# A change to a kernel

A Trainium2 kernel in raw Bass. Each change is traced through the code before it is run; then its result is given, and at the end why.

## The inputs

From the reference program:

~~~python
kernel_name = 'mk_sandwich_d1_jaxref_r4_9a8496'
~~~

The reference program's inputs, by name, type and shape:

~~~text
L0_attn_u: float32 [2, 2048, 256]
L0_attn_in_proj_w: float32 [1024, 256]
L0_attn_out_proj_w: float32 [256, 512]
L0_attn_fwd_conv_w: float32 [512, 1, 4]
L0_attn_fwd_conv_b: float32 [512]
L0_attn_fwd_x_proj_w: float32 [96, 512]
L0_attn_fwd_dt_w: float32 [512, 64]
L0_attn_fwd_dt_b: float32 [512]
L0_attn_fwd_A_log: float32 [512, 16]
L0_attn_fwd_D: float32 [512]
L0_attn_bwd_conv_w: float32 [512, 1, 4]
L0_attn_bwd_conv_b: float32 [512]
L0_attn_bwd_x_proj_w: float32 [96, 512]
L0_attn_bwd_dt_w: float32 [512, 64]
L0_attn_bwd_dt_b: float32 [512]
L0_attn_bwd_A_log: float32 [512, 16]
L0_attn_bwd_D: float32 [512]
L0_ffn_ln1_g: float32 [256]
L0_ffn_ln1_b: float32 [256]
L0_ffn_Wqkv: float32 [256, 768]
L0_ffn_Wproj: float32 [256, 256]
L0_ffn_ln2_g: float32 [256]
L0_ffn_ln2_b: float32 [256]
L0_ffn_Wgate: float32 [256, 8]
L0_ffn_W1: float32 [8, 256, 1024]
L0_ffn_b1: float32 [8, 1024]
L0_ffn_W2: float32 [8, 1024, 256]
L0_ffn_b2: float32 [8, 256]
~~~

## The kernel

This version passes the check below. Parts that the changes do not touch are left out, as marked.

~~~python
from contextlib import ExitStack
import concourse.bass as bass
from concourse import mybir
ACT = mybir.ActivationFunctionType
ALU = mybir.AluOpType
AX_X = mybir.AxisListType.X
F32 = mybir.dt.float32
BF16 = mybir.dt.bfloat16
I32 = mybir.dt.int32
U32 = mybir.dt.uint32
P = 128
B, L, D = 2, 2048, 256
NTOK = B * L
DI = 512
DT = DI // P
NS = 16
TAPS = 4
HALO = TAPS - 1
RANK = 64
C = 512
NC = L // C
JT = C // P
# ... lines 23 to 29 left out
EXP_AND_LN = "natural_log_exp_and_others"
class Stage:
# ... lines 32 to 50 left out
    def sems(self, *names):
        made = [self.memory.enter_context(self.nc.semaphore(f"{self.name}_{n}")) for n in names]
        self.used += made
        return made
# ... lines 55 to 58 left out
def make_constants(nc, st):
    k = {
# ... lines 61 to 66 left out
        "passed": st.sems("passed")[0],
    }
    with Stage(nc, "const") as s:
        (filled, shaped) = s.sems("filled", "shaped")
# ... lines 71 to 88 left out
def hold(eng, k):
    eng.sem_inc(k["passed"], 1)
# ... lines 91 to 94 left out
def project_inputs(nc, k, u, in_wT, xin, sz):
    with Stage(nc, "proj") as s:
# ... lines 97 to 105 left out
        zeros = s.sb("zeros", [P, DT, HALO])
# ... lines 107 to 109 left out
        loaded_x = s.pool_dma_sems("loaded_x0", "loaded_x1")
        stored_x = s.sems("stored_x0", "stored_x1")
        stored_z = s.sems("stored_z0", "stored_z1")
        (loaded_w, stats_done, mv_done, log_done, rstd_done, xn_done, turned, h_act, h_dve,
         x_mm, z_mm, x_out, z_out, zeroed, pads) = s.sems(
            "loaded_w", "stats_done", "mv_done", "log_done", "rstd_done", "xn_done", "turned",
            "h_act", "h_dve", "x_mm", "z_mm", "x_out", "z_out", "zeroed", "pads")
        xview, xinv, szv = tok_view(u), ch_view(xin), tok_view(sz)
        block = s.block()
        @block.sync
        def _(sp):
            sp.dma_start(w[:, :, :], in_wT.rearrange("(k p) m -> p k m", p=P)).then_inc(loaded_w, 16)
            sp.wait_ge(zeroed, 1)
            for b in range(B):
                sp.dma_start(xinv[b, :, :, 0:HALO], zeros[:, :, :]).then_inc(pads, 16)
                sp.dma_start(xinv[b, :, :, HALO + L:], zeros[:, :, :]).then_inc(pads, 16)
            with sp.Fori(0, B) as b:
                for c in range(NC):
                    t = b * NC + c
                    sp.wait_ge(x_out, t * DT + DT + 2 * DT)
                    sp.dma_start(xinv[b, :, :, HALO + c * C:HALO + c * C + C], out_x[c % 2][:, :, :]
# ... lines 131 to 138 left out
        def _(pool):
            pool.memset(zeros[:, :, :], 0.0).then_inc(zeroed, 1)
            with pool.Fori(0, B) as b:
                for c in range(NC):
# ... lines 143 to 145 left out
                    pool.dma_start(xt[c % 2][:, :, :], xview[b, c]).then_inc(loaded_x[c % 2], 16)
        @block.vector
        def _(dve):
            dve.sem_inc(xn_done, 2)
            dve.sem_inc(x_out, 2 * DT)
            dve.sem_inc(stored_x[0], 16)
            dve.sem_inc(stored_x[1], 16)
            with dve.Fori(0, B) as b:
                for c in range(NC):
                    t = b * NC + c
                    x = xt[c % 2]
                    dve.wait_ge(loaded_x[c % 2], b * (NC // 2) * 16 + c // 2 * 16 + 16)
# ... lines 158 to 178 left out
        def _(act):
            act.sem_inc(z_out, 2 * DT)
            act.sem_inc(stored_z[0], 16)
            act.sem_inc(stored_z[1], 16)
            with act.Fori(0, B) as b:
                for c in range(NC):
                    t = b * NC + c
                    act.preload_act_table_set(EXP_AND_LN)
                    act.wait_ge(mv_done, t + 1)
                    act.activation(rstd[:, :], mv[:, :, 1], ACT.Ln, bias=k["eps"][:, :]).then_inc(log_done, 1)
                    act.wait_ge(log_done, t + 1)
                    act.activation(rstd[:, :], rstd[:, :], ACT.Exp, scale=-0.5).then_inc(rstd_done, 1)
                    act.wait_ge(turned, t * KD + 1 + 2)
                    act.activation(hT[:, 0, :], turn[0][:, :], ACT.Copy).then_inc(h_act, 1)
                    act.wait_ge(stored_z[c % 2], b * (NC // 2) * 16 + c // 2 * 16 + 16)
                    for m in range(DT):
                        act.wait_ge(z_mm, t * DT + m + 1)
                        act.activation(out_z[c % 2][:, m, :], mmz[m % 2][:, :], ACT.Silu).then_inc(z_out, 1)
        @block.tensor
        def _(pe):
            pe.sem_inc(turned, 2)
            pe.wait_ge(loaded_w, 16)
            with pe.Fori(0, B) as b:
                for c in range(NC):
                    t = b * NC + c
                    pe.wait_ge(xn_done, t + 3)
                    for q in range(KD):
                        for j in range(JT):
                            last = pe.transpose(turn[q][:, j * P:(j + 1) * P], xn[:, j, q * P:(q + 1) * P],
                                                k["ident"][:, :])
                        last.then_inc(turned, 1)
                    pe.wait_ge(h_act, t + 1)
                    pe.wait_ge(h_dve, t + 1)
                    for m in range(DT):
                        pe.wait_ge(x_out, t * DT + m + 1 + 2 * DT - 2)
                        for q in range(KD):
                            last = pe.matmul(mmx[m % 2][:, :], w[:, q, m * P:(m + 1) * P], hT[:, q, :],
                                             start=q == 0, stop=q == KD - 1)
                        last.then_inc(x_mm, 1)
                        pe.wait_ge(z_out, t * DT + m + 1 + 2 * DT - 2)
                        for q in range(KD):
                            last = pe.matmul(mmz[m % 2][:, :], hT[:, q, m * P:(m + 1) * P], w[:, q, DI:],
                                             start=q == 0, stop=q == KD - 1)
                        last.then_inc(z_mm, 1)
def scan_channels(nc, k, xin, y, convw, convb, xpw_dt, xpw_bc, dtw, dtb, alog, dskip):
    with Stage(nc, "scan") as s:
        W = DT * C
        xw = [s.sb(f"xw{i}", [P, DT, C + HALO]) for i in range(2)]
        diag = s.sb("diag", [P, 2, DT, TAPS, P])
        ddiag = s.sb("ddiag", [P, 2, DT, P])
        cw = s.sb("cw", [P, 2, DT, TAPS])
        cb = s.sb("cb", [P, 2, DT])
        db = s.sb("db", [P, 2, DT])
        dk = s.sb("dk", [P, 2, DT])
        an = s.sb("an", [P, 2, DT, NS])
        wdt = s.sb("wdt", [P, 2, DT, RANK])
        wbc = s.sb("wbc", [P, 2, DT, 96])
        wrk = s.sb("wrk", [RANK, 2, DI])
        pick = s.sb("pick", [96, 2, NS, P], BF16)
        xc = [s.sb(f"xc{i}", [P, DT, C]) for i in range(2)]
        dt = [s.sb(f"dt{i}", [P, DT, C]) for i in range(2)]
        dtx = [s.sb(f"dtx{i}", [P, DT, C]) for i in range(2)]
        ee = s.sb("ee", [P, DT, C])
        uu = s.sb("uu", [P, DT, C])
        rk = s.sb("rk", [RANK, C])
        bc = s.sb("bc", [96, C])
        bc_r = s.sb("bc_r", [96, C])
        bc_m = s.sb("bc_m", [96, C], BF16)
        split = [s.sb(f"split{i}", [96, C], BF16) for i in range(2)]
        dA = [s.sb(f"dA{i}", [P, DT, C]) for i in range(2)]
        dBx = [s.sb(f"dBx{i}", [P, DT, C]) for i in range(2)]
        hh = [s.sb(f"hh{i}", [P, DT, C]) for i in range(2)]
        hC = [s.sb(f"hC{i}", [P, DT, C]) for i in range(2)]
        cs = [s.sb(f"cs{i}", [P, C]) for i in range(2)]
        ysb = s.sb("ysb", [P, JT, DI])
        state = s.sb("state", [P, 2, NS, DT])
        acc = s.ps("acc", [P, JT, DI])
        bps = s.ps("bps", [P, C])
        cps = s.ps("cps", [P, C])
        fr = [s.ps(f"fr{i}", [P, C]) for i in range(2)]
# ... lines 259 to 270 stand in the diff
        UNITS = B * NC * 2
        def all_units(eng, body):
            with eng.Fori(0, B) as b:
                with eng.Fori(0, NC) as c:
                    for d in range(2):
                        body(b, c, d, (b * NC + c) * 2 + d)
        @block.sync
        def _(sp):
            for dst, src in ((cw[:, :, :, :], convw), (cb[:, :, :], convb), (db[:, :, :], dtb), (dk[:, :, :], dskip),
                             (an[:, :, :, :], alog), (wdt[:, :, :, :], xpw_dt), (wbc[:, :, :, :], xpw_bc),
# ... lines 281 to 293 stand in the diff
            for part in range(3):
                pool.wait_ge(picks, part + 1)
                rows = pick[:, :, :, :].rearrange("r w n p -> r (w n) p")
                pool.affine_select(out=rows, in_=rows, compare_op=ALU.not_equal, fill=1.0, base=-32 * part,
                                   pattern=[[-1, 2 * NS], [0, P]], channel_multiplier=1).then_inc(picks, 1)
            pool.sem_inc(hc_ok, 2)
            pool.sem_inc(saved, 2)
            with pool.Fori(0, B) as b:
                pool.wait_ge(saved, b * (2 * NC * NS) + 2)
                hold(pool, k)
                pool.memset(state[:, :, :, :], 0.0).then_inc(zeroed, 1)
                pool.wait_ge(zeroed, b + 1)
                hold(pool, k)
                with pool.Fori(0, NC) as c:
                    for d in range(2):
                        s0 = ((b * NC + c) * 2 + d) * NS
                        for n in range(NS):
                            pool.wait_ge(h_ok, s0 + n + 3)
                            pool.wait_ge(c_copied, s0 + n + 1)
                            pool.wait_ge(acc_ok, s0 + n + 1)
                            hold(pool, k)
                            last = C - 1 if d == 0 else 0
                            pool.tensor_copy(state[:, d, n, :], hh[n % 2][:, :, last]).then_inc(saved, 1)
                            pool.tensor_tensor(hC[n % 2][:, :, :], hh[n % 2][:, :, :],
                                               cs[n % 2][:, :].unsqueeze(1).broadcast_to([P, DT, C]),
                                               ALU.mult).then_inc(hc_ok, 1)
# ... lines 320 to 332 stand in the diff
                if m == 0:
                    act.wait_ge(s_ok, f)
                act.wait_ge(dt_mm, f * DT + m + 1)
                act.activation(ee[:, m, :], fr[m % 2][:, :], ACT.Abs, bias=db[:, d, m:m + 1])
                act.activation(dt[d][:, m, :], fr[m % 2][:, :], ACT.Relu, bias=db[:, d, m:m + 1]
                               ).then_inc(dt_relu, 1)
# ... lines 339 to 371 stand in the diff
            def unit(b, c, d, f):
# ... lines 373 to 402 stand in the diff
            act.wait_ge(y_stored, 16 * (UNITS + 2))
        @block.vector
        def _(dve):
            dve.wait_ge(loaded_w, 16 * NW)
            dve.sem_inc(y_stored, 16)
            dve.sem_inc(h_ok, 2)
            dve.tensor_scalar(an[:, :, :, :], an[:, :, :, :], 80.0, None, ALU.min).then_inc(a_raw, 1)
            for d in range(2):
                for m in range(DT):
                    for j in range(TAPS):
                        dve.tensor_scalar(diag[:, d, m, j, :], k["ident"][:, :], cw[:, d, m, j:j + 1], None, ALU.mult)
                    dve.tensor_scalar(ddiag[:, d, m, :], k["ident"][:, :], dk[:, d, m:m + 1], None, ALU.mult)
            dve.memset(acc[:, :, :], 0.0).then_inc(diags, 1)
            dve.wait_ge(a_raw, 2)
            dve.tensor_scalar(an[:, :, :, :], an[:, :, :, :], -1.0, None, ALU.mult).then_inc(a_ready, 1)
            def front_split(d, f):
                dve.wait_ge(bc_out, f + 1)
                sp = split[d]
                dve.tensor_copy(sp[:, :], bc[:, :]).then_inc(bc_h, 1)
                dve.wait_ge(bc_h, f + 1)
                dve.tensor_tensor(bc_r[:, :], bc[:, :], sp[:, :], ALU.subtract).then_inc(bc_r1, 1)
                dve.wait_ge(bc_r1, f + 1)
                dve.tensor_copy(sp[32:64, :], bc_r[32:64, :])
                dve.tensor_copy(bc_m[64:96, :], bc_r[64:96, :]).then_inc(bc_m1, 1)
                dve.wait_ge(bc_m1, f + 1)
                dve.tensor_tensor(sp[64:96, :], bc_r[64:96, :], bc_m[64:96, :], ALU.subtract).then_inc(bc_ok, 1)
            def front_one_plus(f):
                dve.wait_ge(e_ok, f + 1)
                dve.tensor_scalar(uu[:, :, :], ee[:, :, :], 1.0, None, ALU.add).then_inc(u_ok, 1)
                dve.wait_ge(u_ok, f + 1)
                dve.scalar_tensor_tensor(out=ee[:, :, :], in0=uu[:, :, :], scalar=-1.0, in1=ee[:, :, :],
# ... lines 434 to 443 stand in the diff
                front_split(d, f)
                front_one_plus(f)
                front_softplus(d, f)
            front_all(0, 0)
            dve.wait_ge(front_ok, 1)
            def inject(d, s0, n):
                dve.wait_ge(h_ok, s0 + n + 1)
                dve.wait_ge(b_mm, s0 + n + 1)
                dve.tensor_tensor(dBx[n % 2][:, :, :], dtx[d][:, :, :],
                                  bps[:, :].unsqueeze(1).broadcast_to([P, DT, C]), ALU.mult).then_inc(dbx_ok, 1)
            def scan(d, s0, n):
                dve.wait_ge(dbx_ok, s0 + n + 1)
                dve.wait_ge(da_ok, s0 + n + 1)
                dve.wait_ge(saved, s0 + n + 1)
                dve.wait_ge(hc_ok, s0 + n + 1)
                r = slice(None) if d == 0 else slice(None, None, -1)
                for m in range(DT):
                    last = dve.tensor_tensor_scan(hh[n % 2][:, m, r], dA[n % 2][:, m, r], dBx[n % 2][:, m, r],
                                                  state[:, d, n, m:m + 1], ALU.mult, ALU.add)
                last.then_inc(h_ok, 1)
            def unit(b, c, d, f):
                s0, o, g = f * NS, 1 - d, f + 1
                dve.wait_ge(zeroed, b + 1)
                for n in range(NS):
                    if n + 1 < NS:
                        inject(d, s0, n + 1)
# ... lines 470 to 511 stand in the diff
                    pe.wait_ge(rk_out, f + 1)
                if m >= 2:
# ... lines 514 to 524 stand in the diff
                pe.wait_ge(c_copied, s0 + n)
                pe.matmul(cps[:, :], pick[:, 1, n, :], split[d][:, :], start=True, stop=True).then_inc(c_mm, 1)
            def add(s0, n):
                pe.wait_ge(hc_ok, s0 + n + 3)
                for j in range(JT):
                    for m in range(DT):
                        last = pe.matmul(acc[:, j, m * P:(m + 1) * P], hC[n % 2][:, m, j * P:(j + 1) * P],
# ... lines 532 to 537 stand in the diff
                    if n + 2 < NS:
                        rows(d, s0, n + 2)
                    else:
# ... lines 541 to 562 stand in the diff
            rows(0, 0, 1)
            all_units(pe, unit)
def scan_layouts(i):
    import numpy as np
    def both(name, lay):
        return np.ascontiguousarray(np.stack([lay(np.asarray(i[f"{d}_{name}"])) for d in ("fwd", "bwd")], 1))
    def vec(a):
        return a.reshape(DT, P).T
    def rows(a):
        return a.T.reshape(DT, P, -1).transpose(1, 0, 2)
    return {
        "convw": both("conv_w", lambda a: rows(a[:, 0, :].T)),
        "convb": both("conv_b", vec),
        "xpw_dt": both("x_proj_w", lambda a: rows(a[:RANK])),
        "xpw_bc": both("x_proj_w", lambda a: rows(np.concatenate([a[RANK:]] * 3))),
        "dtw": both("dt_w", lambda a: a.T),
        "dtb": both("dt_b", vec),
        "alog": both("A_log", lambda a: rows(a.T)),
        "dskip": both("D", vec),
    }
def mix_and_qkv(nc, k, y, sz, u, out_wT, g1, b1, wqkv, rope, x1, xf, qk, va):
    with Stage(nc, "mix") as s:
        yf = [s.sb(f"yf{i}", [P, JT, DI]) for i in range(2)]
        yb = [s.sb(f"yb{i}", [P, JT, DI]) for i in range(2)]
        z = [s.sb(f"z{i}", [P, JT, DI]) for i in range(2)]
        ut = [s.sb(f"ut{i}", [P, JT, D]) for i in range(2)]
        tab = s.sb("tab", [P, 2, NC, JT, 2, HD // 2])
        gated = s.sb("gated", [P, JT, DI])
        gT = s.sb("gT", [P, DT, C])
        wo = s.sb("wo", [P, DT, D])
        wq = s.sb("wq", [P, KD, 3 * D])
        gb = s.sb("gb", [P, 2, D])
        stats = s.sb("stats", [P, 3, JT, 6])
        mv = s.sb("mv", [P, 3, JT, 2])
        rstd = s.sb("rstd", [P, 3, JT])
        x1t = s.sb("x1t", [P, JT, D])
        xft = s.sb("xft", [P, JT, D])
        ht = s.sb("ht", [P, JT, D])
        hT = s.sb("hT", [P, KD, C])
        rc = [s.sb(f"rc{i}", [P, 2, 2, H, HD // 2]) for i in range(2)]
        rs = [s.sb(f"rs{i}", [P, 2, 2, H, HD // 2]) for i in range(2)]
        rot = [s.sb(f"rot{i}", [P, 2, H, HD]) for i in range(2)]
        rest = [s.sb(f"rest{i}", [P, 2, H, HD]) for i in range(2)]
        parts = s.sb("parts", [P, JT, 2, H, 6, HD], BF16)
        vt = [s.sb(f"vt{i}", [P, JT, H, HD + 1]) for i in range(2)]
        heads = [s.sb(f"heads{i}", [STACK, 4, 2, C], BF16) for i in range(2)]
        turn = [s.ps(f"turn{i}", [P, C]) for i in range(2)]
        po = s.ps("po", [P, JT, D])
        pqk = s.ps("pqk", [P, 2, 2, H, HD // 2])
        pv = s.ps("pv", [P, D])
        ph = [s.ps(f"ph{i}", [STACK, 2, C], BF16) for i in range(2)]
        loaded = s.sems("loaded0", "loaded1")
        stored_v = s.pool_dma_sems("stored_v0", "stored_v1")
        stored_h = s.pool_dma_sems("stored_h0", "stored_h1")
        (loaded_w, summed, gated_ok, g_turned, g_out, o_mm, st_ok, mv_ok, log_ok, rstd_ok, n_ok, x1_ok, h_ok,
         h_turned, h_out, qk_mm, v_mm, rc_ok, rot_ok, hi_ok, rest_ok, mid_ok, lo_ok, spread, v_out, hd_turned,
         hd_out_a, hd_out_d, ones_ok, x1_read) = s.sems(
            "loaded_w", "summed", "gated_ok", "g_turned", "g_out", "o_mm", "st_ok", "mv_ok", "log_ok", "rstd_ok",
            "n_ok", "x1_ok", "h_ok", "h_turned", "h_out", "qk_mm", "v_mm", "rc_ok", "rot_ok", "hi_ok", "rest_ok",
            "mid_ok", "lo_ok", "spread", "v_out", "hd_turned", "hd_out_a", "hd_out_d", "ones_ok", "x1_read")
        stored_x1, stored_xf = s.pool_dma_sems("stored_x1", "stored_xf")
        NW = 6
        HB = NC // 2
        szv, uv, x1v, xfv = tok_view(sz), tok_view(u), tok_view(x1), tok_view(xf)
        vav = tok_view(va)
        block = s.block()
        def chunks(eng, body):
            with eng.Fori(0, B) as b:
                for c in range(NC):
                    body(b, c, b * NC + c)
        @block.sync
        def _(sp):
            for dst, src in ((wo[:, :, :], out_wT.rearrange("(k p) m -> p k m", p=P)),
                             (wq[:, :, :], wqkv.rearrange("(k p) m -> p k m", p=P)),
                             (gb[:, 0, :], g1.broadcast_to([P, D])), (gb[:, 1, :], b1.broadcast_to([P, D])),
                             (tab[:, 0, :, :, :, :], rope[0]), (tab[:, 1, :, :, :, :], rope[1])):
                sp.dma_start(dst, src).then_inc(loaded_w, 16)
            def load(b, c, t):
# ... lines 641 to 649 left out
        def _(pool):
            for i in range(2):
                pool.memset(vt[i][:, :, :, HD:], 1.0).then_inc(ones_ok, 1)
            pool.sem_inc(gated_ok, 2)
# ... lines 654 to 691 left out
        def _(dve):
            dve.wait_ge(loaded_w, 16 * NW)
            dve.sem_inc(x1_read, 2)
            def normalize(dst, src, which, t, n):
                for j in range(JT):
                    last = dve.bn_stats(stats[:, which, j, :], src[:, j, :])
# ... lines 698 to 700 left out
                for j in range(JT):
                    last = dve.bn_aggr(mv[:, which, j, :], stats[:, which, j, :])
                last.then_inc(mv_ok, 1)
                dve.wait_ge(rstd_ok, n + 1)
                for j in range(JT):
                    last = dve.tensor_scalar(dst[:, j, :], src[:, j, :], mv[:, which, j, 0:1],
                                             rstd[:, which, j:j + 1], ALU.subtract, ALU.mult)
                last.then_inc(n_ok, 1)
                dve.wait_ge(n_ok, n + 1)
            def chunk(b, c, t):
                i, nth = c % 2, b * HB + c // 2
                dve.wait_ge(loaded[i], nth * 64 + 64)
                dve.tensor_tensor(yf[i][:, :, :], yf[i][:, :, :], yb[i][:, :, :], ALU.add).then_inc(summed, 1)
# ... lines 714 to 716 left out
                dve.tensor_tensor(x1t[:, :, :], x1t[:, :, :], ut[i][:, :, :], ALU.add).then_inc(x1_ok, 1)
                dve.wait_ge(x1_ok, t + 1)
                dve.sem_inc(x1_read, 1)
# ... lines 720 to 723 left out
                dve.tensor_tensor(ht[:, :, :], ht[:, :, :], gb[:, 0:1, :].broadcast_to([P, JT, D]), ALU.mult
                                  ).then_inc(h_ok, 1)
                dve.wait_ge(h_ok, t * 2 + 1)
                dve.tensor_tensor(ht[:, :, :], ht[:, :, :], gb[:, 1:2, :].broadcast_to([P, JT, D]), ALU.add
                                  ).then_inc(h_ok, 1)
                for j in range(JT):
# ... lines 730 to 732 left out
                    for dst, which in ((co, 0), (si, 1)):
                        last = dve.tensor_tensor(
                            dst[:, :, :, :, :].rearrange("p w f h e -> p w (f h) e"),
                            pqk[:, :, :, :, :].rearrange("p w f h e -> p w (f h) e"),
                            tab[:, which, c, j, :, :].unsqueeze(2).broadcast_to([P, 2, 2 * H, HD // 2]), ALU.mult)
# ... lines 738 to 741 left out
                    dve.tensor_tensor(r[:, :, :, HD // 2:], si[:, :, 0, :, :], co[:, :, 1, :, :], ALU.add
# ... lines 743 to 756 left out
        def _(act):
            act.wait_ge(ones_ok, 2)
            def rstd_of(which, n):
                act.wait_ge(mv_ok, n + 1)
                act.activation(rstd[:, which, :], mv[:, which, :, 1], ACT.Ln, bias=k["eps"][:, :]).then_inc(log_ok, 1)
                act.wait_ge(log_ok, n + 1)
                act.activation(rstd[:, which, :], rstd[:, which, :], ACT.Exp, scale=-0.5).then_inc(rstd_ok, 1)
            def chunk(b, c, t):
# ... lines 765 to 769 left out
                for which in range(3):
                    rstd_of(which, t * 3 + which)
# ... lines 772 to 794 left out
            act.preload_act_table_set(EXP_AND_LN)
            chunks(act, chunk)
        @block.tensor
        def _(pe):
            pe.wait_ge(loaded_w, 16 * NW)
            def chunk(b, c, t):
# ... lines 801 to 816 left out
                pe.wait_ge(h_ok, t * 2 + 2)
# ... lines 818 to 858 left out
def attend(nc, k, qk, va, pick_heads, attnT):
# ... lines 860 to 876 left out
    with Stage(nc, "attend") as s:
# ... lines 878 to 898 left out
        loaded = s.sems("loaded0", "loaded1")
        (loaded_v, loaded_pick, mx_ok, ones_ok, filled, v_ok, s1_mm, s1_read, m_ok, hi_ok, mr_ok, mid_ok, lo_ok, m_turned,
         m_rows, m_in, s2_mm, s2_read, pv_ok, pv_out, added, lden_ok, rden_ok, out_ok) = s.sems(
# ... lines 902 to 968 left out
        def _(dve):
            dve.memset(mx[:, :, :], -3.0e38).then_inc(mx_ok, 1)
            dve.sem_inc(s1_read, 2)
# ... lines 972 to 1020 left out
        def _(act):
            act.sem_inc(s2_read, 2)
            act.preload_act_table_set(EXP_AND_LN)
            act.wait_ge(filled, 4)
            def evacuate(i, n, nth, qc):
                act.wait_ge(pv_ok, n * NQ + (ends[qc] + 1) // 2)
                act.wait_ge(added, nth * NC)
                act.activation(sums[i][:, qc, :], pv[:, :], ACT.Copy).then_inc(pv_out, 1)
            def invert(nth, qc):
                v = nth * NC + qc
                act.wait_ge(added, v + 1)
                act.activation(lden[:, :], px[32:64, :], ACT.Ln).then_inc(lden_ok, 1)
# ... lines 1033 to 1035 left out
            def head(b, hp, i, n, nth):
                for st, (qc, quad, half) in enumerate(second):
# ... lines 1038 to 1052 left out
                    if st - 2 in ends:
                        evacuate(i, n, nth, ends.index(st - 2))
                    if i == 1 and st - 1 in ADD_AT:
                        invert(nth, ADD_AT[st - 1])
                evacuate(i, n, nth, NC - 1)
# ... lines 1058 to 1061 left out
        def _(pe):
            pe.sem_inc(s2_mm, N2)
# ... lines 1064 to 1066 left out
            def maxima(n1, i1, nth1, st, which=slice(None)):
                for j, (t, c) in list(enumerate(first[st]))[which]:
# ... lines 1069 to 1101 left out
            def values(n, i, st):
# ... lines 1103 to 1107 left out
                for g in range(QUAD):
                    last = pe.matmul(pv[32 * g:32 * g + 32, :], vs[i][:, quad * QUAD + g, :], buf[:, g, :],
                                     start=quad == 0, stop=quad == qc, skip_group_check=True)
                last.then_inc(pv_ok, 1)
            def add(nth, qc):
# ... lines 1113 to 1123 left out
            def head(b, hp, i, n, nth):
                pe.wait_ge(v_ok, n + 1)
                for st in range(N2):
# ... lines 1127 to 1138 left out
                    if i == 1 and st in ADD_AT:
                        add(nth, ADD_AT[st])
                begin(n + 1, 1 - i)
                values(n, i, N2 - 1)
                if i == 1:
                    add(nth, NC - 1)
# ... lines 1145 to 1153 left out
def route(nc, k, attnT, xf, wproj, g2, b2, wgate, expert_iota, x3, exp_in, slots, gates):
    with Stage(nc, "route") as s:
# ... lines 1156 to 1190 left out
        loaded = s.sems("loaded0", "loaded1")
        sent = s.pool_dma_sems("sent0", "sent1")
        (stored_x3,) = s.pool_dma_sems("stored_x3")
        (loaded_w, tri0, tri_ok, base_ok, o_mm, x3_ok, st_ok, mv_ok, log_ok, rstd_ok, n_ok, h_ok,
         h_turned, h_out_a, h_out_d, g_mm, max_ok, sub_ok, ex_ok, sum_ok, rec_ok, gt_ok, top_ok, topi_ok,
         chosen_ok, hot_ok, mask_ok, c_mm, rank_ok, prod_ok, place_ok, over_ok, based, slot_ok, send_ok) = s.sems(
            "loaded_w", "tri0", "tri_ok", "base_ok", "o_mm", "x3_ok", "st_ok", "mv_ok", "log_ok",
            "rstd_ok", "n_ok", "h_ok", "h_turned", "h_out_a", "h_out_d", "g_mm", "max_ok", "sub_ok", "ex_ok",
            "sum_ok", "rec_ok", "gt_ok", "top_ok", "topi_ok", "chosen_ok", "hot_ok", "mask_ok", "c_mm", "rank_ok",
# ... lines 1200 to 1244 left out
        def _(dve):
            dve.wait_ge(loaded_w, 16 * NW)
            dve.memset(base[:, :], 0.0).then_inc(base_ok, 1)
            dve.sem_inc(x3_ok, 2)
            def chunk(b, c, t, i, nth):
# ... lines 1250 to 1252 left out
                dve.tensor_tensor(x3t[:, :, :], po[:, :, :], xt[i][:, :, :], ALU.add).then_inc(x3_ok, 1)
# ... lines 1254 to 1269 left out
                dve.tensor_tensor(h[:, :, :], h[:, :, :], gb[:, 0:1, :].broadcast_to([P, JT, D]), ALU.mult
                                  ).then_inc(h_ok, 1)
                dve.wait_ge(h_ok, t * 2 + 1)
                dve.tensor_tensor(h[:, :, :], h[:, :, :], gb[:, 1:2, :].broadcast_to([P, JT, D]), ALU.add
                                  ).then_inc(h_ok, 1)
# ... lines 1275 to 1282 left out
                dve.tensor_reduce(den[:, :], ex[:, :, :], AX_X, ALU.add).then_inc(sum_ok, 1)
# ... lines 1284 to 1306 left out
                dve.wait_ge(c_mm, t)
                dve.tensor_tensor(mask[:, :, :], hot[:, :, 0, :], hot[:, :, 1, :], ALU.add).then_inc(mask_ok, 1)
                dve.wait_ge(c_mm, t + 1)
                dve.wait_ge(base_ok, t + 1)
                dve.tensor_tensor(rank[:, :, :], pc[:, 0:JT, :], base[:, :].unsqueeze(1).broadcast_to([P, JT, E]),
                                  ALU.add).then_inc(rank_ok, 1)
                dve.wait_ge(rank_ok, t + 1)
                dve.tensor_tensor(base[:, :], base[:, :], pc[:, JT, :], ALU.add).then_inc(base_ok, 1)
# ... lines 1315 to 1318 left out
                dve.tensor_reduce(place[:, :, :], prod[:, :, :, :], AX_X, ALU.add).then_inc(place_ok, 1)
                dve.wait_ge(place_ok, t + 1)
                dve.tensor_scalar(over[:, :, :], place[:, :, :], float(CAP), None, ALU.is_gt)
                dve.tensor_scalar(clipped[:, :, :], place[:, :, :], float(CAP), -1.0, ALU.min, ALU.add
                                  ).then_inc(over_ok, 1)
                dve.wait_ge(over_ok, t + 1)
                dve.scalar_tensor_tensor(out=slot_f[:, :, :], in0=chosen[:, :, :], scalar=float(CAP),
                                         in1=clipped[:, :, :], op0=ALU.mult, op1=ALU.add).then_inc(based, 1)
# ... lines 1327 to 1329 left out
                dve.scalar_tensor_tensor(out=send[i][:, :, :], in0=over[:, :, :], scalar=BIG_SLOT,
                                         in1=slot_f[:, :, :], op0=ALU.mult, op1=ALU.add).then_inc(send_ok, 1)
                dve.tensor_scalar(clipped[:, :, :], over[:, :, :], -1.0, 1.0, ALU.mult, ALU.add
# ... lines 1333 to 1338 left out
        def _(act):
            def chunk(b, c, t, i, nth):
                act.wait_ge(mv_ok, t + 1)
                act.activation(rstd[:, :], mv[:, :, 1], ACT.Ln, bias=k["eps"][:, :]).then_inc(log_ok, 1)
# ... lines 1343 to 1348 left out
            act.preload_act_table_set(EXP_AND_LN)
            chunks(act, chunk)
        @block.tensor
        def _(pe):
# ... lines 1353 to 1361 left out
            def chunk(b, c, t, i, nth):
                pe.wait_ge(x3_ok, t + 2)
                project(t, i, nth)
                pe.wait_ge(h_ok, t * 2 + 2)
# ... lines 1366 to 1384 left out
                last.then_inc(c_mm, 1)
            chunks(pe, chunk)
def run_experts(nc, k, exp_in, w1, b1, w2, b2, exp_out):
# ... lines 1388 to 1390 left out
    with Stage(nc, "experts") as s:
# ... lines 1392 to 1401 left out
        py = [s.ps(f"py{i}", [P, D]) for i in range(2)]
        loaded = s.sems("loaded0", "loaded1")
        stored = s.pool_dma_sems("stored0", "stored1")
        (turned, x_out, h_mm, h_ok, y_mm, y_ok, done) = s.sems("turned", "x_out", "h_mm", "h_ok", "y_mm", "y_ok",
# ... lines 1406 to 1426 left out
        def _(pool):
            def store(e, i, nth):
                for ch in range(CH):
                    pool.wait_ge(y_ok, e * ST + (ch + 1) * JT)
# ... lines 1431 to 1436 left out
        def _(dve):
            def body(e, i, nth):
# ... lines 1439 to 1443 left out
                for j in range(ST):
# ... lines 1445 to 1447 left out
                    dve.tensor_tensor(yt[j // JT][:, j % JT, :], py[j % 2][:, :], b2t[i][:, :], ALU.add
                                      ).then_inc(y_ok, 1)
            experts(dve, body)
        @block.scalar
        def _(act):
            def body(e, i, nth):
                act.wait_ge(loaded[i], nth * (16 * NL) + 16 * NL)
                for q in range(NH):
# ... lines 1456 to 1458 left out
                    act.activation(hid[ch][:, f, :], ph[q % 2][:, :], ACT.Gelu, bias=b1t[i][:, f:f + 1]
                                   ).then_inc(h_ok, 1)
            experts(act, body)
        @block.tensor
        def _(pe):
            pe.sem_inc(done, 2)
            def body(e, i, nth):
# ... lines 1466 to 1476 left out
                for q in range(NH):
                    ch, f = q // FT, q % FT
                    if q < 2:
                        pe.wait_ge(h_ok, e * NH)
                    else:
                        pe.wait_ge(h_ok, e * NH + q - 1)
# ... lines 1483 to 1486 left out
                for j in range(ST):
                    ch = j // JT
                    pe.wait_ge(h_ok, e * NH + (ch + 1) * FT)
                    if j < 2:
                        pe.wait_ge(y_ok, e * ST)
                    else:
                        pe.wait_ge(y_ok, e * ST + j - 1)
# ... lines 1494 to 1497 left out
                pe.wait_ge(y_ok, (e + 1) * ST)
                pe.sem_inc(done, 1)
            experts(pe, body)
def combine(nc, k, exp_out, slots, gates, x3, x1, out):
    with Stage(nc, "combine") as s:
        idx = k["offsets"]
        gt = [s.sb(f"gt{i}", [P, JT, 2]) for i in range(2)]
        rows = [s.sb(f"rows{i}", [P, JT, 2, D]) for i in range(2)]
# ... lines 1506 to 1511 left out
        loaded = s.sems("loaded0", "loaded1")
        fetched = s.pool_dma_sems("fetched0", "fetched1")
        stored = s.sems("stored0", "stored1")
        (idx_ok, one_ok, two_ok, st_ok, mv_ok, log_ok, rstd_ok, n_ok, out_ok) = s.sems(
# ... lines 1516 to 1531 left out
        def _(pool):
            def fetch(b, c, t, i, nth):
# ... lines 1534 to 1539 left out
                for j in range(JT):
                    for w in range(2):
                        pool.indirect_dma_start(
                            out=rows[i][:, j, w, :], out_offset=None, in_=exp_out,
# ... lines 1544 to 1547 left out
        def _(dve):
            dve.sem_inc(out_ok, 2)
            dve.sem_inc(two_ok, 2)
            def chunk(b, c, t, i, nth):
# ... lines 1552 to 1554 left out
                for j in range(JT):
                    last = dve.scalar_tensor_tensor(out=x3t[i][:, j, :], in0=rows[i][:, j, 0, :],
                                                    scalar=gt[i][:, j, 0:1], in1=x3t[i][:, j, :], op0=ALU.mult,
                                                    op1=ALU.add)
                last.then_inc(one_ok, 1)
                dve.wait_ge(one_ok, t + 1)
                for j in range(JT):
                    last = dve.scalar_tensor_tensor(out=ot[i][:, j, :], in0=rows[i][:, j, 1, :],
                                                    scalar=gt[i][:, j, 1:2], in1=x3t[i][:, j, :], op0=ALU.mult,
                                                    op1=ALU.add)
# ... lines 1565 to 1580 left out
                dve.tensor_tensor(ot[i][:, :, :], ot[i][:, :, :], x1t[i][:, :, :], ALU.add).then_inc(out_ok, 1)
            chunks(dve, chunk)
        @block.scalar
        def _(act):
            def chunk(b, c, t, i, nth):
                act.wait_ge(mv_ok, t + 1)
                act.activation(rstd[:, :], mv[:, :, 1], ACT.Ln, bias=k["eps"][:, :]).then_inc(log_ok, 1)
# ... lines 1588 to 1591 left out
            act.preload_act_table_set(EXP_AND_LN)
# ... lines 1593 to 1595 left out
def clear_slots(nc, exp_in):
    ROWS = 8
    with Stage(nc, "clear") as s:
        zeros = s.sb("zeros", [P, ROWS * D])
        zeroed, stored = s.sems("zeroed", "stored")
# ... lines 1601 to 1603 left out
        def _(pool):
            pool.memset(zeros[:, :], 0.0).then_inc(zeroed, 1)
        @block.sync
        def _(sp):
            sp.wait_ge(zeroed, 1)
# ... lines 1609 to 1611 left out
def sandwich_block(nc, a, out):
    def scratch(name, shape, dt=F32):
        return nc.dram_tensor(f"scratch_{name}", shape, dt, kind="Internal").ap()
    xin = scratch("xin", (B, DI, L + 2 * HALO))
# ... lines 1616 to 1668 left out
~~~

## The check

Each version is built for the chip and then run in the instruction-level simulator with its race detector on. The run must end, and the outputs must be finite and agree with the reference within bounds. A version can fail by a data race, a semaphore race, a deadlock, NaN or inf, wrong values, a read of memory that it has not written, or a refusal by the build. The simulator fills memory that was never written with NaN and refuses most reads of bytes that still belong to an earlier tile. The race detector takes semaphore waits and drains, with what follows from them, as order. Queue order serves between TensorE's matmuls and transposes, except in the row-tile case below; on another engine it does not order a compute instruction's write after an earlier compute instruction's read, whatever the distance. It also counts as data races, when nothing orders them, two engines on one PSUM bank and 32-partition quadrant, reads included; two matmuls from different row tiles of one tiling mode into one bank and quadrant; and two Pool instructions in which different Q7 cores both read or both write the same 16 partitions, the cores being counted from each operand's start partition. A wait on an engine's compute instruction covers its earlier compute instructions. Most reads of SBUF or PSUM bytes last written under another tensor's name are refused, padding included.

## Change 1, to the kernel above

~~~diff
--- before.py
+++ after.py
@@ -259,12 +259,12 @@
         loaded_x = s.sems("loaded_x0", "loaded_x1")
         (loaded_w, diags, a_raw, a_ready, conv_mm, conv_out, bc_mm, rk_mm, bc_out, rk_out, bc_h, bc_r1,
          bc_m1, bc_ok, dt_mm, dt_relu, e_ok, u_ok, d_ok, ln_ok, s_ok, dt_ok, front_ok,
-         b_mm, c_mm, b_used, c_copied, da_ok, dbx_ok, h_ok, hc_ok, acc_ok, y_ok, y_out, y_stored,
-         zeroed, saved, x_read, picks) = s.sems(
+         b_mm, c_mm, c_copied, da_ok, dbx_ok, h_ok, hc_ok, acc_ok, y_out, y_stored,
+         zeroed, saved, silu_ok, skip_ok, picks) = s.sems(
             "loaded_w", "diags", "a_raw", "a_ready", "conv_mm", "conv_out", "bc_mm", "rk_mm", "bc_out",
             "rk_out", "bc_h", "bc_r1", "bc_m1", "bc_ok", "dt_mm", "dt_relu", "e_ok", "u_ok", "d_ok",
-            "ln_ok", "s_ok", "dt_ok", "front_ok", "b_mm", "c_mm", "b_used", "c_copied", "da_ok", "dbx_ok", "h_ok",
-            "hc_ok", "acc_ok", "y_ok", "y_out", "y_stored", "zeroed", "saved", "x_read", "picks")
+            "ln_ok", "s_ok", "dt_ok", "front_ok", "b_mm", "c_mm", "c_copied", "da_ok", "dbx_ok", "h_ok",
+            "hc_ok", "acc_ok", "y_out", "y_stored", "zeroed", "saved", "silu_ok", "skip_ok", "picks")
         NW = 8
         xinv = ch_view(xin)
         block = s.block()
@@ -281,13 +281,14 @@
                              (wrk[:, :, :], dtw)):
                 sp.dma_start(dst, src).then_inc(loaded_w, 16)
             def load(b, c, d, f):
-                sp.wait_ge(x_read, f + 1)
+                sp.wait_ge(conv_out, f * DT)
                 hold(sp, k)
                 at = c * C if d == 0 else (NC - 1 - c) * C + HALO
                 sp.dma_start(xw[d][:, :, :], xinv[b][:, :, bass.ds(at, C + HALO)]).then_inc(loaded_x[d], 16)
             all_units(sp, load)
-            sp.wait_ge(x_read, UNITS + 1)
-            sp.dma_start(xw[0][:, :, :], xinv[0][:, :, 0:C + HALO]).then_inc(loaded_x[0], 16)
+            for d in range(2):
+                sp.wait_ge(conv_out, (UNITS + d) * DT)
+                sp.dma_start(xw[d][:, :, :], xinv[0][:, :, 0:C + HALO]).then_inc(loaded_x[d], 16)
         @block.gpsimd
         def _(pool):
             pool.memset(pick[:, :, :, :], 0.0).then_inc(picks, 1)
@@ -320,13 +321,21 @@
         @block.scalar
         def _(act):
             def front_conv(d, f, m):
+                if m == 0 and not (isinstance(f, int) and f == 0):
+                    act.wait_ge(skip_ok, f - 1)
+                    act.wait_ge(front_ok, f - 1)
                 act.wait_ge(conv_mm, f * DT + m + 1)
-                act.activation(xc[d][:, m, :], fr[m % 2][:, :], ACT.Silu, bias=cb[:, d, m:m + 1]
+                act.activation(xc[d][:, m, :], fr[m % 2][:, :], ACT.Identity, bias=cb[:, d, m:m + 1]
                                ).then_inc(conv_out, 1)
-            def front_proj(d, f):
+            def front_silu(d, f):
+                act.wait_ge(conv_out, (f + 2) * DT)
+                act.activation(xc[d][:, :, :], xc[d][:, :, :], ACT.Silu).then_inc(silu_ok, 1)
+                act.preload_act_table_set(EXP_AND_LN)
+            def front_bc(d, f):
                 act.wait_ge(bc_r1, f)
                 act.wait_ge(bc_mm, f + 1)
                 act.activation(bc[:, :], fr[0][0:96, :], ACT.Copy).then_inc(bc_out, 1)
+            def front_rk(d, f):
                 act.wait_ge(rk_mm, f + 1)
                 act.activation(rk[:, :], fr[1][0:RANK, :], ACT.Copy).then_inc(rk_out, 1)
             def front_dt(d, f, m):
@@ -339,33 +348,37 @@
             def front_exp(f):
                 act.wait_ge(dt_relu, (f + 1) * DT)
                 act.activation(ee[:, :, :], ee[:, :, :], ACT.Exp, scale=-1.0).then_inc(e_ok, 1)
-            def front_log(f):
-                act.wait_ge(d_ok, f + 1)
-                act.activation(uu[:, :, :], uu[:, :, :], ACT.Ln).then_inc(ln_ok, 1)
+            def front_log(d, f):
+                act.wait_ge(u_ok, f + 1)
+                act.activation(dtx[d][:, :, :], uu[:, :, :], ACT.Ln).then_inc(ln_ok, 1)
             def front_all(d, f):
                 for m in range(DT):
                     front_conv(d, f, m)
-                front_proj(d, f)
+                front_silu(d, f)
+                front_bc(d, f)
+                front_rk(d, f)
                 for m in range(DT):
                     front_dt(d, f, m)
                 front_exp(f)
-                front_log(f)
+                front_log(d, f)
+            act.sem_inc(conv_out, DT)
             act.wait_ge(a_raw, 1)
             act.activation(an[:, :, :, :], an[:, :, :, :], ACT.Exp).then_inc(a_raw, 1)
             front_all(0, 0)
             act.wait_ge(a_ready, 1)
             def evacuate(f):
-                act.wait_ge(y_ok, f + 1)
+                act.wait_ge(acc_ok, f * NS + 2)
                 act.wait_ge(y_stored, f * 16 + 16)
                 act.activation(ysb[:, :, :], acc[:, :, :], ACT.Copy).then_inc(y_out, 1)
             def store(f):
                 act.wait_ge(y_out, f + 1)
                 act.dma_start(y[f], ysb[:, :, :]).then_inc(y_stored, 16)
-            def decay_and_c(d, s0, n):
+            def decay(d, s0, n):
                 act.wait_ge(h_ok, s0 + n + 1)
                 for m in range(DT):
                     last = act.activation(dA[n % 2][:, m, :], dt[d][:, m, :], ACT.Exp, scale=an[:, d, m, n:n + 1])
                 last.then_inc(da_ok, 1)
+            def c_rows(s0, n):
                 act.wait_ge(c_mm, s0 + n + 1)
                 act.wait_ge(hc_ok, s0 + n + 1)
                 act.activation(cs[n % 2][:, :], cps[:, :], ACT.Copy).then_inc(c_copied, 1)
@@ -373,30 +386,41 @@
                 s0, o, g = f * NS, 1 - d, f + 1
                 for n in range(NS):
                     if n + 1 < NS:
-                        decay_and_c(d, s0, n + 1)
+                        decay(d, s0, n + 1)
                     else:
-                        act.wait_ge(front_ok, g + 1)
-                        decay_and_c(o, s0 + NS, 0)
+                        act.wait_ge(dt_ok, g + 1)
+                        decay(o, s0 + NS, 0)
+                    if n == 1:
+                        evacuate(f)
+                    if n == 14:
+                        front_log(o, g)
+                    if n + 1 < NS:
+                        c_rows(s0, n + 1)
+                    else:
+                        c_rows(s0 + NS, 0)
                     if n == 0:
-                        evacuate(f)
-                    if n == 1:
+                        front_conv(o, g, 0)
+                        front_conv(o, g, 1)
+                    if n == 2:
                         store(f)
-                    if n in (2, 3):
-                        for m in range(2 * n - 4, 2 * n - 2):
-                            front_conv(o, g, m)
-                        act.preload_act_table_set(EXP_AND_LN)
-                    if n == 5:
-                        front_proj(o, g)
-                    if n in (7, 8):
-                        for m in range(2 * n - 14, 2 * n - 12):
+                    if n == 3:
+                        front_conv(o, g, 2)
+                    if n == 4:
+                        front_conv(o, g, 3)
+                        front_silu(o, g)
+                    if n == 7:
+                        front_bc(o, g)
+                    if n == 8:
+                        front_rk(o, g)
+                    if n in (10, 11):
+                        for m in range(2 * n - 20, 2 * n - 18):
                             front_dt(o, g, m)
-                    if n == 9:
+                    if n == 12:
                         front_exp(g)
-                    if n == 11:
-                        front_log(g)
             act.wait_ge(front_ok, 1)
             act.preload_act_table_set(EXP_AND_LN)
-            decay_and_c(0, 0, 0)
+            decay(0, 0, 0)
+            c_rows(0, 0)
             all_units(act, unit)
             evacuate(UNITS)
             store(UNITS)
@@ -434,10 +458,11 @@
                                          op0=ALU.add, op1=ALU.subtract).then_inc(d_ok, 1)
             def front_softplus(d, f):
                 dve.wait_ge(ln_ok, f + 1)
-                dve.scalar_tensor_tensor(out=uu[:, :, :], in0=uu[:, :, :], scalar=0.0, in1=ee[:, :, :],
+                dve.wait_ge(d_ok, f + 1)
+                dve.scalar_tensor_tensor(out=dtx[d][:, :, :], in0=dtx[d][:, :, :], scalar=0.0, in1=ee[:, :, :],
                                          op0=ALU.max, op1=ALU.subtract).then_inc(s_ok, 1)
                 dve.wait_ge(s_ok, f + 1)
-                dve.tensor_tensor(dt[d][:, :, :], dt[d][:, :, :], uu[:, :, :], ALU.add).then_inc(dt_ok, 1)
+                dve.tensor_tensor(dt[d][:, :, :], dt[d][:, :, :], dtx[d][:, :, :], ALU.add).then_inc(dt_ok, 1)
                 dve.wait_ge(dt_ok, f + 1)
                 dve.tensor_tensor(dtx[d][:, :, :], dt[d][:, :, :], xc[d][:, :, :], ALU.mult).then_inc(front_ok, 1)
             def front_all(d, f):
@@ -470,42 +495,42 @@
                     else:
                         inject(o, s0 + NS, 0)
                     scan(d, s0, n)
-                    if n == 6:
+                    if n == 8:
                         front_split(o, g)
-                    if n == 10:
+                    if n == 13:
                         front_one_plus(g)
-                    if n == 12:
+                    if n == 14:
                         front_softplus(o, g)
             inject(0, 0, 0)
             all_units(dve, unit)
         @block.tensor
         def _(pe):
             pe.wait_ge(loaded_w, 16 * NW)
-            pe.sem_inc(x_read, 2)
             pe.sem_inc(acc_ok, 2)
             pe.wait_ge(diags, 1)
-            pe.sem_inc(y_ok, 1)
-            def front_conv(d, f, nth, m):
-                if m == 0:
-                    pe.wait_ge(loaded_x[d], nth * 16 + 16)
-                    pe.wait_ge(dt_relu, f * DT)
-                if m >= 2:
-                    pe.wait_ge(conv_out, f * DT + m - 1)
-                for j in range(TAPS):
+            def front_conv(d, f, nth, taps):
+                for m, j in taps:
+                    if j == 0:
+                        if m == 0:
+                            pe.wait_ge(loaded_x[d], nth * 16 + 16)
+                        if m >= 2:
+                            pe.wait_ge(conv_out, (f + 1) * DT + m - 1)
+                        elif not (isinstance(f, int) and f == 0):
+                            pe.wait_ge(dt_relu, (f - 1) * DT + m + 3)
                     o = j if d == 0 else HALO - j
                     last = pe.matmul(fr[m % 2][:, :], diag[:, d, m, j, :], xw[d][:, m, o:o + C],
                                      start=j == 0, stop=j == TAPS - 1)
-                last.then_inc(conv_mm, 1)
-            def front_proj(d, f):
-                pe.wait_ge(conv_out, f * DT + DT)
-                pe.sem_inc(x_read, 1)
-                for m in range(DT):
-                    last = pe.matmul(fr[0][0:96, :], wbc[:, d, m, :], xc[d][:, m, :], start=m == 0, stop=m == DT - 1)
-                last.then_inc(bc_mm, 1)
-                for m in range(DT):
-                    last = pe.matmul(fr[1][0:RANK, :], wdt[:, d, m, :], xc[d][:, m, :], start=m == 0,
+                    if j == TAPS - 1:
+                        last.then_inc(conv_mm, 1)
+            def front_proj(d, f, steps):
+                for which, m in steps:
+                    if m == 0 and which == 0:
+                        pe.wait_ge(silu_ok, f + 1)
+                    rows, w = ((96, wbc), (RANK, wdt))[which]
+                    last = pe.matmul(fr[which][0:rows, :], w[:, d, m, :], xc[d][:, m, :], start=m == 0,
                                      stop=m == DT - 1)
-                last.then_inc(rk_mm, 1)
+                    if m == DT - 1:
+                        last.then_inc((bc_mm, rk_mm)[which], 1)
             def front_dt(d, f, m):
                 if m == 0:
                     pe.wait_ge(bc_out, f + 1)
@@ -514,11 +539,13 @@
                     pe.wait_ge(dt_relu, f * DT + m - 1)
                 pe.matmul(fr[m % 2][:, :], wrk[:, d, m * P:(m + 1) * P], rk[:, :], start=True, stop=True
                           ).then_inc(dt_mm, 1)
-            for m in range(DT):
-                front_conv(0, 0, 0, m)
-            front_proj(0, 0)
+            all_taps = [(m, j) for m in range(DT) for j in range(TAPS)]
+            all_steps = [(which, m) for which in range(2) for m in range(DT)]
+            front_conv(0, 0, 0, all_taps)
+            front_proj(0, 0, all_steps)
             for m in range(DT):
                 front_dt(0, 0, m)
+            front_conv(1, 1, 0, all_taps[0:8])
             def rows(d, s0, n):
                 pe.wait_ge(dbx_ok, s0 + n)
                 pe.matmul(bps[:, :], pick[:, 0, n, :], split[d][:, :], start=True, stop=True).then_inc(b_mm, 1)
@@ -532,6 +559,16 @@
                                          k["ident"][:, :], start=n == 0 and m == 0, stop=False, is_transpose=True,
                                          skip_group_check=True)
                 last.then_inc(acc_ok, 1)
+            def skip(d, j):
+                for m in range(DT):
+                    last = pe.matmul(acc[:, j, m * P:(m + 1) * P], xc[d][:, m, j * P:(j + 1) * P],
+                                     ddiag[:, d, m, :], start=False, stop=False, skip_group_check=True)
+                if j == JT - 1:
+                    last.then_inc(skip_ok, 1)
+            late_taps = {1: all_taps[8:11], 2: all_taps[11:14], 3: all_taps[14:16]}
+            steps = {5: all_steps[0:3], 6: all_steps[3:6], 7: all_steps[6:8]}
+            early_taps = {13: all_taps[0:3], 14: all_taps[3:6], 15: all_taps[6:8]}
+            skips = {4: 0, 8: 1, 11: 2, 12: 3}
             def unit(b, c, d, f):
                 s0, o, g = f * NS, 1 - d, f + 1
                 for n in range(NS):
@@ -541,22 +578,17 @@
                         if n + 2 == NS:
                             pe.wait_ge(bc_ok, f + 2)
                         rows(o, s0 + NS, n + 2 - NS)
+                    front_conv(o, g, 0, late_taps.get(n, []))
+                    front_proj(o, g, steps.get(n, []))
+                    if n in (9, 10):
+                        for m in range(2 * n - 18, 2 * n - 16):
+                            front_dt(o, g, m)
+                    front_conv(d, f + 2, b * NC + c + 1, early_taps.get(n, []))
                     if n == 0:
                         pe.wait_ge(y_out, f + 1)
                     add(s0, n)
-                    if n in (1, 2):
-                        for m in range(2 * n - 2, 2 * n):
-                            front_conv(o, g, b * NC + c + d, m)
-                    if n == 4:
-                        front_proj(o, g)
-                    if n in (6, 7):
-                        for m in range(2 * n - 12, 2 * n - 10):
-                            front_dt(o, g, m)
-                for j in range(JT):
-                    for m in range(DT):
-                        last = pe.matmul(acc[:, j, m * P:(m + 1) * P], xc[d][:, m, j * P:(j + 1) * P],
-                                         ddiag[:, d, m, :], start=False, stop=m == DT - 1, skip_group_check=True)
-                last.then_inc(y_ok, 1)
+                    if n in skips:
+                        skip(d, skips[n])
             pe.wait_ge(bc_ok, 1)
             pe.wait_ge(picks, 4)
             rows(0, 0, 0)
~~~

### Trace

1. Inventory, in diff order.
- Semaphores: `b_used`, `y_ok`, `x_read` go; `silu_ok`, `skip_ok` come.
- SP: `load` waits on `conv_out`; two trailing loads instead of one.
- ACT: `front_conv` writes `xc` with Identity and a separate in-place Silu follows; `front_proj` splits into bc and rk; `front_log` writes `dtx[d]` from `uu` after `u_ok`; `conv_out` is seeded with DT; `evacuate` waits on `acc_ok`; decay and `c_rows` split; the schedule over n moves.
- DVE: softplus works in `dtx[d]`; split moves from n=6 to 8, one_plus from 10 to 13, softplus from 12 to 14.
- PE: conv taps and projection steps are spread out; taps 0..7 of unit f+2 go early into `fr[0]`, `fr[1]`; the skip product goes at n=4, 8, 11, 12 into `acc` banks.

2. `conv_out` values. Seed 4; unit k ends at (k+2)*4. Load f waits f*4: f=0 gives 0, f=1 gives 4 (the seed), f=2 gives 8 (unit 0 finished). `xw[d]` was last read by unit f-2, so each load is covered. With UNITS=16 the trailing loads wait 64 and 68, after units 14 and 15. PE's early taps in unit 15 need `loaded_x[1]` at (8+1)*16=144, which is eight loads plus one. In unit 14, `loaded_x[0]` likewise reaches 144. Counts agree.

3. `fr` banks. Can early taps overwrite a bank still being read? For unit 1 at the start, m=0 waits `dt_relu` at 3 (the m=2 read of `fr[0]`) and m=1 waits 4 (`fr[1]`). In unit f at n=13 the value is (f+1)*4+3, unit g's own dt. Late taps m=2 and m=3 wait `conv_out` at (g+1)*4+1 and +2, the evacuations of m=0 and m=1. Projection waits `silu_ok` at f+1, after all four evacuations. The taps of a group are split by matmuls in other banks only, so no `start` clears its bits.

4. `xc[d]` overwrite. Earlier readers in unit f-2 are the projection (ACT has waited on `bc_mm`, `rk_mm`), skip (`skip_ok` at f-1) and the DVE product (`front_ok` at f-1). Silu waits (f+2)*4 before reading Identity's output. For f=0 that is 8, seed 4 plus 4. All are covered.

5. `acc`. `evacuate(f)` waits f*16+2, which the last add of unit f-1 meets. Its skips come at n≤12, before adds 13 to 15, and matmuls complete in program order, so they are included. For f=0 the value 2 comes from a `sem_inc` placed before PE's `diags` wait. Does ACT then read the DVE memset unordered? ACT has passed `act.wait_ge(front_ok, 1)`, a later DVE instruction, so the memset is covered. No matmul into `acc` now has `stop=True`; the Trainium skill's PSUM page says `last_mm` has no observable effect. The skip's four column blocks in each bank add onto bits set by add(0).

6. Deadlock trial. PE in unit f, n=0, waits `y_out` at f+1, now produced at ACT n=1. To get there ACT needs `c_mm` s0+2 (rows issued in the previous unit), conv taps issued at n=13..15 of that unit, and `h_ok` s0+3 (scan 0). Scan 0 needs nothing from add(0), nor does Pool's n=0, which wants `acc_ok` s0+1. No cycle. At n=10, PE's dt m=2 waits on ACT's dt m=0; ACT needs `c_mm` s0+12 from PE n=9 and `hc_ok` s0+12 from Pool n=9. That moves too. At n=14, ACT's Ln waits for `u_ok` from DVE n=13; DVE softplus after scan 14 waits for `ln_ok`. It is produced.

7. `dtx[o]` overwritten by ACT's Ln at n=14. Its last readers are unit f-1's injects on DVE; ACT has waited on later `h_ok` values. `uu` and `ee` reuse is covered by `ln_ok` and `s_ok`. Decay for the next unit reads `dt[o]` after `dt_ok` at g+1, which is its final write.

8. Now the readers of the final `dtx[o]`. The writer is DVE's last softplus line, `dve.tensor_tensor(dtx[d]..., dt[d]..., xc[d]..., ALU.mult).then_inc(front_ok, 1)`. The reader is `inject(o, s0 + NS, 0)` at n=15, also DVE. What stands between them? `inject` waits `h_ok` at s0+17 and `b_mm` at s0+17, and the printed unit body has no `front_ok` wait.
- `h_ok` is seeded with 2, so scan n reaches s0+n+3. The value s0+17 is scan 14.
- Before the change softplus ran after scan 12, so scans 13 and 14 followed it and the wait on scan 14 covered the product.
- Now the n=14 body is `inject(15)`, `scan(14)`, softplus. Scan 14 precedes the product, so that wait no longer covers it.
- `b_mm` at s0+17 comes from PE rows(0) at n=14. It waited `dbx_ok` s0+16 (inject 15, before scan 14), `c_copied` s0+16 and `bc_ok` f+2. `c_copied` s0+16 is ACT's `c_rows` at n=14, after Ln but not after `front_ok`. None includes the product.

9. Is DVE queue order enough for this read after write? The Trainium skill's VectorE page says the DRAIN does not make a same-engine read-after-write safe without a semaphore, and reports stale tails. The detector takes only waits and drains as order on this engine. For unit 0 the pair is: product writes `dtx[1]` for g=1, then inject reads `dtx[1]` as the next engine instruction, its waits being `h_ok` 17 and `b_mm` 17. The opening `dve.wait_ge(front_ok, 1)` covers only unit 0's own front, and ACT's and PE's `front_ok` chains do not lead back to DVE before this read.

10. Other softplus links are closed: `ln_ok`, `d_ok`, `s_ok`, `dt_ok` each precede their reader. No new operand is out of place: ACT writes SBUF, and PE reads fp32 SBUF into `acc`. The new in-place Silu is ordered.

11. Weighing. The steps up to n=14 of unit 0 hold, and no deadlock or semaphore fault appeared. The one open edge is `dtx[o]` between the product and `inject(o, s0 + NS, 0)`. It is present in every unit and first met at n=15 of unit 0. The forecast is a data race on SBUF.

Verdict before the run: it fails with a data race (chance of passing: 6 in 100).

### Result

The version failed with a data race.

~~~text
RaceCondition: Single-core race (core 0)
READ(scan_dtx1) without proper synchronization with prior op WRITE(scan_dtx1) which is DVE instruction #275, but this READ is only synchronized with DVE instructions through #274.
Prior Instruction I-2119 : DVE TensorTensor wait:S[scan_dt_ok]>=R[DVE_tmp_2020] out=[dt.float32@scan_dtx1_set:[[2048, 128], [1, 2048]]] in=[dt.float32@scan_dt1_set:[[2048, 128], [1, 2048]], dt.float32@scan_xc1_set:[[2048, 128], [1, 2048]]] op=AluOpType.mult  update:S[scan_front_ok]++1
Current Instruction I-2124 : DVE TensorTensor wait:S[scan_b_mm]>=R[DVE_tmp_2120] out=[dt.float32@scan_dBx0_set:[[2048, 128], [1, 2048]]] in=[dt.float32@scan_dtx1_set:[[2048, 128], [1, 2048]], dt.float32@scan_bps_set:[[512, 128], [0, 4], [1, 512]]] op=AluOpType.mult  update:S[scan_dbx_ok]++1
~~~

## Trying a fix

Step 8 of the trace found this fault: WRITE #275, I-2119, is its softplus product into `dtx1`, and READ I-2124 is its `inject(o, s0 + NS, 0)`, ordered only through #274. The repair must supply a DVE wait on `front_ok` at `g + 1` before that inject.

~~~diff
--- before.py
+++ after.py
@@ -494,4 +494,5 @@
                         inject(d, s0, n + 1)
                     else:
+                        dve.wait_ge(front_ok, g + 1)
                         inject(o, s0 + NS, 0)
                     scan(d, s0, n)
~~~

`front_ok` reaches 1 after unit 0's front and `g + 1` after unit g's product, so the wait counts exactly the write that `inject` reads, and covers the later injects too. The product precedes it on DVE at n=14 and needs only `ln_ok` from ACT, which does not wait for inject(o), so no cycle appears. The remaining risk is a second race hidden by this first one in the moved convolution, Silu or skip work. Chance of passing: 88 in 100.

The patched version passed the check.

The run confirms that the wait orders the product before the read and that no further fault shows in the simulator; the patched version was not run on a chip. It cures the fault and undoes no part of the change. "The repair must supply a DVE wait on `front_ok`" is too strong: by the printed waits, calling `front_softplus(o, g)` before `scan(d, s0, 14)` would also do.

## Why change 1 failed

The rule is that a Vector read of bytes an earlier Vector instruction wrote needs a wait that covers the writer, or a drain between them. It comes from the check's text. Before the change, scans 13 and 14 came after the product, so the `h_ok` wait for scan 14 covered it. The VectorE page's stale cases are a [P,1] scalar and a reread tail; here a full-width read starts at the oldest element, so harm on a chip is unclear.

The trace in hindsight. The forecast was right, but step 8 has one false detail: in `rows`, `pe.wait_ge(c_copied, s0 + n)` stands after the matmul that posts `b_mm`, so `b_mm` at s0+17 did not wait for `c_copied` s0+16, only for s0+15 from the previous `rows`. With less order behind `b_mm`, the finding stands. Step 8 decided the case, and step 9 named the first pair. Step 9 also speaks of "PE's `front_ok` chains", though no printed PE line waits for `front_ok`; this leaves the finding unchanged. The pass of the patched version, in the simulator, settles the doubts of steps 2 to 7 on `conv_out` counts, `fr` banks, `xc`, `acc` and deadlock so far as the check goes.

To carry over. When a VectorE write is moved later in an unrolled schedule, recount which instruction each wait of its next reader stands for: a semaphore wait that covered the write only because it named a later instruction on the same engine stops covering it once the write passes that instruction.
